# A change to a kernel

A Trainium2 kernel in raw Bass. Each change is traced through the code before it is run; then its result is given, and at the end why.

## The inputs

From the reference program:

~~~python
kernel_name = 'mk_seq_preln_d1_jaxref_r8_cdaf72'
_drawn_inputs = setup_inputs
def setup_inputs(seed: int=0):
    np.random.seed(seed)
    _w = jnp.asarray
    def _L0_attn_setup():
        import jax, jax.numpy as jnp
        import numpy as np
        E = 128
        H = 16
        HD = E // H
        MAX_REL = 20
        key = jax.random.key(seed)
        ks = jax.random.split(key, 12)
        B, S = (4, 128)
        def lin_w(k):
            return jax.random.normal(k, (E, E), dtype=jnp.float32) * (1.0 / np.sqrt(E))
        return {'hidden_states': jax.random.normal(ks[0], (B, S, E), dtype=jnp.float32), 'Wq': lin_w(ks[1]), 'bq': jnp.zeros((E,), jnp.float32), 'Wk': lin_w(ks[2]), 'bk': jnp.zeros((E,), jnp.float32), 'Wv': lin_w(ks[3]), 'bv': jnp.zeros((E,), jnp.float32), 'Wo': lin_w(ks[4]), 'bo': jnp.zeros((E,), jnp.float32), 'rel_k': jax.random.uniform(ks[5], (2 * MAX_REL + 1, HD), jnp.float32, -0.24, 0.24), 'rel_v': jax.random.uniform(ks[6], (2 * MAX_REL + 1, HD), jnp.float32, -0.24, 0.24)}
    _L0_attn_in = _L0_attn_setup()
    def _L0_ffn_setup():
        import jax, jax.numpy as jnp
        import numpy as np
        DIM = 128
        HIDDEN = 384
        SCALE = 1.0 / 127.0
        def _dequant(w_int, dtype):
            return w_int.astype(dtype) * jnp.asarray(SCALE, dtype)
        key = jax.random.key(seed)
        k_x, k_g, k_u, k_d = jax.random.split(key, 4)
        x = jax.random.normal(k_x, (4, 256, DIM), dtype=jnp.float32)
        w_gate = jax.random.randint(k_g, (HIDDEN, DIM), -127, 128, dtype=jnp.int32)
        w_up = jax.random.randint(k_u, (HIDDEN, DIM), -127, 128, dtype=jnp.int32)
        w_down = jax.random.randint(k_d, (DIM, HIDDEN), -127, 128, dtype=jnp.int32)
        return {'x': x, 'w_gate': w_gate, 'w_up': w_up, 'w_down': w_down}
    _L0_ffn_in = _L0_ffn_setup()
    _d = {'L0_attn_hidden_states': _L0_attn_in['hidden_states'], 'L0_attn_Wq': _L0_attn_in['Wq'], 'L0_attn_bq': _L0_attn_in['bq'], 'L0_attn_Wk': _L0_attn_in['Wk'], 'L0_attn_bk': _L0_attn_in['bk'], 'L0_attn_Wv': _L0_attn_in['Wv'], 'L0_attn_bv': _L0_attn_in['bv'], 'L0_attn_Wo': _L0_attn_in['Wo'], 'L0_attn_bo': _L0_attn_in['bo'], 'L0_attn_rel_k': _L0_attn_in['rel_k'], 'L0_attn_rel_v': _L0_attn_in['rel_v'], 'L0_ffn_w_gate': _L0_ffn_in['w_gate'], 'L0_ffn_w_up': _L0_ffn_in['w_up'], 'L0_ffn_w_down': _L0_ffn_in['w_down']}
    _x0 = _d['L0_attn_hidden_states']
    _d['L0_attn_hidden_states'] = jax.random.normal(jax.random.fold_in(jax.random.key(seed), 1), (16, 512, 128), dtype=_x0.dtype)
    del _x0
    return _d
def setup_inputs(seed=0):
    import zlib
    import numpy as np
    out = dict(_drawn_inputs(seed))
    spreads = {'L0_attn_bq': (0.0, 0.53),
     'L0_attn_bk': (0.0, 0.8),
     'L0_attn_bv': (0.0, 0.1),
     'L0_attn_bo': (0.0, 0.1)}
    factors = {'L0_attn_rel_k': 2.784}
    for name, (base, spread) in spreads.items():
        noise = np.random.default_rng([zlib.crc32(name.encode()), seed]).standard_normal(out[name].shape)
        drawn = base * np.exp(spread * noise) if base else spread * noise
        out[name] = jnp.asarray(drawn.astype(out[name].dtype))
    for name, factor in factors.items():
        out[name] = (out[name] * factor).astype(out[name].dtype)
    return out
~~~

## The kernel

This version passes the check below. Parts that the changes do not touch are left out, as marked.

~~~python
from contextlib import ExitStack
import numpy as np
import concourse.bass as bass
from concourse import mybir
F32 = mybir.dt.float32
BF16 = mybir.dt.bfloat16
I32 = mybir.dt.int32
ALU = mybir.AluOpType
ACT = mybir.ActivationFunctionType
AX_X, AX_XY = mybir.AxisListType.X, mybir.AxisListType.XY
ONES_BF16 = float(np.array([0x3F803F80], np.uint32).view(np.float32)[0])
P = 128
B, S, E = 16, 512, 128
H, HD = 16, 8
REL = 20
NREL = 2 * REL + 1
T = S // P
U = B * T
F = 384
FC = F // P
EPS = 1e-5
SLOTS = 6
K_SLOT = {0: (0, 3, 5), 1: (1, 4), 2: (2,)}
# ... lines 24 to 39 stand in the diff
NQ4 = 4
ZLO_0 = P + REL - QB
ZLO_W = ZLO_0 + P
ZHI_0 = -QB
ZHI_W = ZHI_0 + REL + P
EXT_0 = 176
EXT = 2 * EXT_0 + 1
VW = 2 * T * H * V16
VGW = VW + 4 * T * H
def bc(ap, axis, n):
    ap = ap.unsqueeze(axis)
    shape = list(ap.shape)
    shape[axis] = n
    return ap.to_broadcast(shape)
class At:
    def __init__(self, it, c, per, total):
        self.it, self.c, self.per, self.total = it, c, per, total
        self.fixed = isinstance(it, int)
    def plus(self, n):
        return At(self.it, self.c + n, self.per, self.total)
    def count(self, each=1, extra=0):
        return self.it * (self.per * each) + (self.c * each + extra)
    def even(self, n):
        return self.it * (self.per // (2 * n)) + self.c // (2 * n)
    def exists(self):
        return not self.fixed or 0 <= self.it * self.per + self.c < self.total
    def since(self, n):
        return not self.fixed or self.it * self.per + self.c >= n
# ... lines 68 to 75 left out
class Memory:
    def __init__(self, nc, ctx):
        self.nc, self.ctx = nc, ctx
    def sb(self, name, shape, dt=F32):
        return self.ctx.enter_context(self.nc.sbuf_tensor(name, shape, dt))
    def ps(self, name, shape, dt=F32):
        return self.ctx.enter_context(self.nc.psum_tensor(name, shape, dt))
    def sem(self, name):
        return self.ctx.enter_context(self.nc.semaphore(name))
def setup_constants(nc, m, k, d):
    s_ld, s_id, s_z, s_vg, s_v = (m.sem("su_" + n) for n in ("loaded", "pool", "zero", "values", "vector"))
    ones = m.sb("su_ones", [P, P])
# ... lines 88 to 98 left out
    def toeplitz_k(dst, width, origin):
        for j in range(QB):
            src = bass.AP(d["rkx"].tensor, EXT_0 - origin - j, [[0, SLOTS], [EXT, HD], [1, width]])
            loads.append((dst[QROW * j:QROW * j + OPR, :], src))
    def toeplitz_v(dst, nq, first):
        src = bass.AP(d["rvx"].tensor, (EXT_0 + first) * HD, [[HD, P], [1, nq * HD]])
# ... lines 105 to 119 left out
    with nc.Block() as block:
        @block.sync
        def _(sp):
            sp.wait_ge(s_z, 1)
            for dst, src in loads:
                sp.dma_start(dst, src).then_inc(s_ld, 16)
        @block.gpsimd
        def _(pool):
            n = 0
            def link(ins):
                nonlocal n
                n += 1
                ins.then_inc(s_id, 1)
                pool.wait_ge(s_id, n)
# ... lines 134 to 137 left out
            for b in range(WR):
                w = k["wmask"][b * WB * HD:(b + 1) * WB * HD, :]
                link(nc.gpsimd.affine_select(out=w, in_=ones[b * WB * HD:(b + 1) * WB * HD, 0:WB], compare_op=ALU.is_ge, fill=0.0,
                                             base=-HD * (WB - 1), pattern=[[HD, WB]], channel_multiplier=1))
                link(nc.gpsimd.affine_select(out=w, in_=w, compare_op=ALU.is_ge, fill=0.0,
# ... lines 143 to 157 stand in the diff
        @block.vector
        def _(dve):
            n = 0
            def link(ins):
                nonlocal n
                n += 1
                ins.then_inc(s_v, 1)
                dve.wait_ge(s_v, n)
# ... lines 166 to 173 stand in the diff
            link(nc.vector.tensor_scalar(z[:, ZLO_W:], z[:, ZLO_W:], rkj[:, 1:2], None, ALU.subtract))
            for part in range(PARTS):
                link(nc.vector.tensor_copy(zp[:, :], z[:, :]))
# ... lines 177 to 188 left out
                link(nc.vector.tensor_tensor(k["bv2"][:, side, :].rearrange("p (h d) -> p h d", d=HD),
                                             bvb[:, :].rearrange("p (h d) -> p h d", d=HD),
                                             bc(rvb[:, side, :], 1, H), ALU.add))
# ... lines 192 to 209 left out
        ins = nc.vector.bn_stats(tmp["st"][:, t, :], x[:, t, :])
# ... lines 211 to 213 left out
        ins = nc.vector.bn_aggr(tmp["mv"][:, t, :], tmp["st"][:, t, :])
    ins.then_inc(s_var, 1)
def inverse_deviation(nc, pool, k, tmp, at, s_var, s_eps, s_rstd):
    pool.wait_ge(s_var, at.count(1, 1))
    nc.gpsimd.tensor_tensor(tmp["std"][:, :], tmp["mv"][:, :, 1], k["eps"][:, 0:1].to_broadcast([P, T]), ALU.add).then_inc(s_eps, 1)
    pool.wait_ge(s_eps, at.count(1, 1))
    nc.gpsimd.tensor_tensor(tmp["rstd"][:, :], tmp["std"][:, :], k["root"][:, 0:1].to_broadcast([P, T]), ALU.pow).then_inc(s_rstd, 1)
def layernorm_rows(nc, x, xn, tmp):
    for t in range(T):
        ins = nc.vector.tensor_scalar(xn[:, t, :], x[:, t, :], tmp["mv"][:, t, 0:1], tmp["rstd"][:, t:t + 1],
                                      ALU.subtract, ALU.mult)
    return ins
# ... lines 226 to 237 stand in the diff
    xnT = m.sb("a_xnT", [P, S])
    QF = [m.sb(f"a_qf{p}", [P, S]) for p in range(2)]
    PB = [m.sb(f"a_parts{p}", [P, 2, PARTS, S], BF16) for p in range(2)]
    VT = k["vg"]
    VR = [m.sb(f"a_vr{p}", [P, S]) for p in range(2)]
# ... lines 243 to 249 left out
    PR = [m.ps(f"a_pr{p}", [P, 2, S]) for p in range(2)]
# ... lines 251 to 256 left out
    def at0(c):
        return At(0, c, 2, B)
    with nc.Block() as block:
        @block.sync
        def _(sp):
            def load_x(at):
                sp.dma_start(X[at.c % 2][:, :, :],
                             d["x"][bass.ds(at.count(), 1)].rearrange("o (t p) e -> p (o t) e", p=P)).then_inc(x_in[at.c % 2], 16)
            load_x(at0(0))
            load_x(at0(1))
            def step(at):
# ... lines 268 to 274 left out
                v, guard = (d[n][bass.ds(at.count(), 1)].rearrange("o p t -> p (o t)") for n in ("v", "guard"))
# ... lines 276 to 353 left out
        def _(act):
            def rows(at):
# ... lines 356 to 359 left out
            def part(at, n, part, bank):
# ... lines 361 to 403 left out
        def _(dve):
            def linker(at, done):
                def link(ins):
                    nonlocal done
                    done += 1
                    ins.then_inc(s["dv"], 1)
                    dve.wait_ge(s["dv"], at.count(NLINK, done))
# ... lines 411 to 413 left out
                def link(ins):
                    ins.then_inc(s["stats"], 1)
                    dve.wait_ge(s["stats"], at.count(1, 1))
# ... lines 417 to 426 left out
            def step(at):
# ... lines 428 to 435 left out
                nc.vector.tensor_tensor(dr[:, :], pd[:, :], db[:, 0, :], ALU.subtract).then_inc(s["dsplit"], 1)
# ... lines 437 to 451 left out
            run(dve, step, 2, B)
def stage_attend(nc, m, k, d):
# ... lines 454 to 483 stand in the diff
        return abs(t - i) <= 1
    def blocks(t, i, g):
# ... lines 486 to 497 stand in the diff
            def load_v(at):
                p = (at.c // T) % 2
                batch = bass.ds(at.it * 2 + at.c // T, 1)
                sp.dma_start(VR[p][:, :], d["v"][batch].rearrange("o p c -> (o p) c")).then_inc(v_in[p], 16)
                sp.dma_start(VG[p][:, VW:], d["guard"][batch].rearrange("o p c -> (o p) c")).then_inc(v_in[p], 16)
            def guard_rows(at):
                sp.wait_ge(s["mt_copied"], at.count(1, 1))
# ... lines 505 to 512 stand in the diff
            guard_rows(at0(0))
            def unit(at):
# ... lines 515 to 521 stand in the diff
                    sp.dma_start(d["xo"][bass.ds(at.count(1, -2), 1)].rearrange("o p c -> (o p) c"), XN[at.c % 2][:, :])\
                        .then_inc(xo_out[at.c % 2], 16)
                if at.plus(1).exists():
                    guard_rows(at.plus(1))
# ... lines 526 to 528 left out
                sp.dma_start(d["xo"][u], XN[u % 2][:, :]).then_inc(xo_out[u % 2], 16)
            for p in range(2):
# ... lines 531 to 599 stand in the diff
                if t == 0 and at.since(1):
# ... lines 601 to 634 stand in the diff
                pe.wait_ge(s["mp_ready"], at.count(1, 1))
                nc.tensor.transpose(MIB, NP[:, :, :].rearrange("p c h -> p (c h)"), idb[:, :]).then_inc(s["mt_ready"], 1)
            def output_transposes(at):
                pe.wait_ge(s["xt_ready"], at.count(1, 1))
                for g in range(NQ4):
                    ins = nc.tensor.transpose(MI[:, g * P:(g + 1) * P], XT[:, g * P:(g + 1) * P], k["ident"][:, :])
# ... lines 641 to 658 stand in the diff
                        if c == 1:
# ... lines 660 to 695 stand in the diff
        def _(act):
            def exponentials(at, c):
# ... lines 698 to 714 stand in the diff
                    act.wait_ge(s["m_out"], at.count(16))
                nc.scalar.copy(MT[:, :], MI[0:6 * H, 0:P // 2].bitcast(BF16)).then_inc(s["mt_copied"], 1)
            def output_copy(at):
                act.wait_ge(s["pv_ready"], at.count(1, 1))
                if at.since(1):
                    act.wait_ge(s["xtt_ready"], at.count(1))
                nc.scalar.copy(XT[:, :], PV[:, :]).then_inc(s["xt_ready"], 1)
            guard_copy(at0(0))
# ... lines 723 to 731 stand in the diff
        @block.vector
# ... lines 733 to 766 stand in the diff
                dve.wait_ge(s["xtt_ready"], at.count(1, 1))
                v = MI[:, :].rearrange("p (n c) -> p n c", c=32)
                nc.vector.reciprocal(RD[:, :], v[:, :, HD]).then_inc(s["rd"], 1)
                dve.wait_ge(s["rd"], at.count(1, 1))
                if at.since(2):
                    dve.wait_ge(xo_out[at.c % 2], at.even(1) * 16)
# ... lines 773 to 798 stand in the diff
    XNT = [m.sb(f"c_xnT{p}", [P, S]) for p in range(2)]
    xn, fin, aT = m.sb("c_xn", [P, T, E]), m.sb("c_fin", [P, T, E]), m.sb("c_aT", [P, S])
    sg, hh = m.sb("c_sg", [P, FC, S]), m.sb("c_hh", [P, FC, S])
    tmp = {"st": m.sb("c_st", [P, T, 6]), "mv": m.sb("c_mv", [P, T, 2]), "std": m.sb("c_std", [P, T]),
           "rstd": m.sb("c_rstd", [P, T]), "gap": m.sb("c_gap", [P, 1])}
    pA, pT, py, po = (m.ps(f"c_p{n}", [P, S]) for n in ("a", "t", "y", "o"))
# ... lines 805 to 809 left out
    def at0(c):
        return At(0, c, 2, B)
    with nc.Block() as block:
        @block.sync
        def _(sp):
            def load(at):
                p = at.c % 2
                sp.dma_start(XA[p][:, :, :], d["xo"][bass.ds(at.count(T), T)].rearrange("t p e -> p t e")).then_inc(x_in[p], 16)
                sp.dma_start(X[p][:, :, :], d["x"][bass.ds(at.count(), 1)].rearrange("o (t p) e -> p (o t) e", p=P)).then_inc(x_in[p], 16)
            load(at0(0))
            load(at0(1))
            def step(at):
# ... lines 822 to 825 left out
                sp.dma_start(d["out"][bass.ds(at.count(), 1)].rearrange("o (t p) e -> p (o t) e", p=P), fin[:, :, :]).then_inc(s["out"], 16)
# ... lines 827 to 829 left out
        def _(pool):
            def biased(at):
                x = X[at.c % 2]
                pool.wait_ge(x_in[at.c % 2], at.even(1) * 32 + 32)
                nc.gpsimd.tensor_tensor(x[:, :, :], x[:, :, :], bc(k["bo"][:, :], 1, T), ALU.add).then_inc(s["xb"], 1)
# ... lines 835 to 928 left out
        def _(dve):
# ... lines 930 to 937 left out
                def link(ins):
                    ins.then_inc(s["dv"], 1)
                    dve.wait_ge(s["dv"], at.count(1, 1))
# ... lines 941 to 946 left out
            def hidden(at, c):
# ... lines 948 to 951 left out
                nc.vector.tensor_tensor(hh[:, c, :], sg[:, c, :], PU[(at.c * FC + c) % 2][:, :], ALU.mult).then_inc(s["hid"], 1)
            residual(at0(0))
            normalise(at0(0))
            def step(at):
# ... lines 956 to 966 left out
                nc.vector.tensor_tensor(fin[:, :, :], po[:, :].rearrange("p (t e) -> p t e", t=T), X1[at.c % 2][:, :, :],
                                        ALU.add).then_inc(s["fin"], 1)
            run(dve, step, 2, B)
def program(nc, d):
# ... lines 971 to 974 left out
    with ExitStack() as keep:
        m = Memory(nc, keep)
        k = {"ident": m.sb("ident", [P, P]), "wmask": m.sb("wmask", [P, WB]),
             "red": m.sb("red", [P, WR, V16]), "z": m.sb("z", [P, ZLO_W + ZHI_W], BF16),
             "tvd": m.sb("tvd", [P, P * HD]), "tvm": m.sb("tvm", [P, CW * HD]), "tvp": m.sb("tvp", [P, CW * HD]),
             "wq": m.sb("wq", [P, P]), "wk": m.sb("wk", [P, P]), "wv": m.sb("wv", [P, P]), "wo": m.sb("wo", [P, P]),
             "bq": m.sb("bq", [P, 1]), "bk0": m.sb("bk0", [P, 1]), "relend": m.sb("relend", [P, H]),
             "bv2": m.sb("bv2", [P, 2, P]), "bo": m.sb("bo", [P, P]), "relbd": m.sb("relbd", [P, 2, H * REL], BF16),
             "wg": m.sb("wg", [P, F]), "wu": m.sb("wu", [P, F]), "wd": m.sb("wd", [P, FC, P]),
# ... lines 984 to 991 stand in the diff
            with ExitStack() as ctx:
                stage(nc, Memory(nc, ctx), k, d)
def kernel(**inputs):
# ... lines 995 to 1001 left out
    arrays = {
# ... lines 1003 to 1007 left out
        "rkj": np.tile(rel_k[[0, NREL - 1]].T, (SLOTS, 1)),
# ... lines 1009 to 1019 left out
~~~

## The check

Each version is built for the chip and then run in the instruction-level simulator with its race detector on. The run must end, and the outputs must be finite and agree with the reference within bounds. A version can fail by a data race, a semaphore race, a deadlock, NaN or inf, wrong values, a read of memory that it has not written, or a refusal by the build. The simulator fills memory that was never written with NaN and refuses most reads of bytes that still belong to an earlier tile. The race detector takes semaphore waits and drains, with what follows from them, as order. Queue order serves between TensorE's matmuls and transposes, except in the row-tile case below; on another engine it does not order a compute instruction's write after an earlier compute instruction's read, whatever the distance. It also counts as data races, when nothing orders them, two engines on one PSUM bank and 32-partition quadrant, reads included; two matmuls from different row tiles of one tiling mode into one bank and quadrant; and two Pool instructions in which different Q7 cores both read or both write the same 16 partitions, the cores being counted from each operand's start partition. A wait on an engine's compute instruction covers its earlier compute instructions. Most reads of SBUF or PSUM bytes last written under another tensor's name are refused, padding included.

## Change 1, to the kernel above

~~~diff
--- before.py
+++ after.py
@@ -24,16 +24,20 @@
 Q_SLOT = {0: (0, 1, 2), 1: (3, 4), 2: (5,)}
 PARTS = 3
 OPR = SLOTS * HD
-GROW = 96
+HALF = 64
+HP = P // HALF
+HH = H // HP
+GROW = OPR
 DROW = GROW + 3
 ROWS = DROW + 3
 HG = 8
 NG = H // HG
 SUB = T * NG
+NBANK = 3
 QB = 2
 QROW = 64
 QROWS = QROW * (QB - 1) + OPR
-WB = 8
+WB = 4
 WR = P // (WB * HD)
 CW = -(-REL // WB) * WB
 V16 = 16
@@ -143,15 +147,10 @@
                                              base=HD * WB - 1, pattern=[[-HD, WB]], channel_multiplier=-1))
             link(nc.gpsimd.memset(k["red"][:, :, :], 0.0))
             for p in range(2):
-                nc.gpsimd.memset(k["q"][p][:, :, :].rearrange("p h t -> p (h t)").bitcast(F32), 0.0)
                 nc.gpsimd.memset(k["qd"][p][:, :, :].rearrange("p h t -> p (h t)").bitcast(F32), 0.0)
                 nc.gpsimd.memset(k["vg"][p][:, 0:VW], 0.0).then_inc(s_vg, 1)
         @block.scalar
         def _(act):
-            act.wait_ge(s_id, 1)
-            for lo, hi, value in ((0, GROW, 0.0), (GROW, P, 1.0)):
-                nc.scalar.activation(k["k"][1][lo:hi, :, :].rearrange("p h t -> p (h t)"),
-                                     ones[lo:hi, 0:1].to_broadcast([hi - lo, H * S]), ACT.Copy, scale=value)
             act.wait_ge(s_ld, 16 * len(loads))
             for dst, src in ((k["wg"][:, :], wgi[:, :]), (k["wu"][:, :], wui[:, :]), (k["wd"][:, :, :], wdi[:, :, :])):
                 nc.scalar.activation(dst, src, ACT.Copy, scale=float(np.float32(1.0 / 127.0)))
@@ -166,8 +165,9 @@
             for tile in (z, rkj, slot):
                 ins = nc.vector.memset(tile[:, :], 0.0)
             ins.then_inc(s_z, 1)
-            nc.vector.memset(k["k"][0][0:GROW, :, :], 0.0)
-            nc.vector.memset(k["k"][0][GROW:P, :, :].rearrange("p h t -> p (h t)").bitcast(F32), ONES_BF16)
+            for p in range(2):
+                nc.vector.memset(k["k"][p][:, :, :].rearrange("p h t -> p (h t)").bitcast(F32), ONES_BF16)
+                nc.vector.memset(k["q"][p][:, :, :].rearrange("p h t -> p (h t)").bitcast(F32), 0.0)
             dve.wait_ge(s_ld, 16 * len(loads))
             dve.wait_ge(s_id, 3 + 2 * WR + 1)
             link(nc.vector.tensor_scalar(z[:, 0:ZLO_W], z[:, 0:ZLO_W], rkj[:, 0:1], None, ALU.subtract))
@@ -226,12 +226,15 @@
 def load_score_operands(sp, k, d, batch, p):
     for name, dst, slots_of in (("kop", k["k"][p], K_SLOT), ("qop", k["q"][p], Q_SLOT)):
         for part, slots in slots_of.items():
-            src = d[name][bass.ds(batch, 1), part].rearrange("o (d h) t -> (o d) h t", h=H)
-            if name == "qop":
-                sp.dma_start(dst[slots[0] * HD:(slots[-1] + 1) * HD, :, :], bc(src, 0, len(slots))).then_inc(k["kq_in"][p], 16)
-            else:
-                for n in slots:
-                    sp.dma_start(dst[n * HD:(n + 1) * HD, :, :], src).then_inc(k["kq_in"][p], 16)
+            src = d[name][bass.ds(batch, 1), part].rearrange("o (d hh hp) t -> hp (o d) hh t", hp=HP, hh=HH)
+            for hp in range(HP):
+                row = HALF * hp
+                if name == "qop":
+                    sp.dma_start(dst[row + slots[0] * HD:row + (slots[-1] + 1) * HD, :, :],
+                                 bc(src[hp], 0, len(slots))).then_inc(k["kq_in"][p], 16)
+                else:
+                    for n in slots:
+                        sp.dma_start(dst[row + n * HD:row + (n + 1) * HD, :, :], src[hp]).then_inc(k["kq_in"][p], 16)
 def stage_project(nc, m, k, d):
     X = [m.sb(f"a_x{p}", [P, T, E]) for p in range(2)]
     xn = m.sb("a_xn", [P, T, E])
@@ -454,30 +457,33 @@
     K, Q, VG = k["k"], k["q"], k["vg"]
     QD = k["qd"]
     PR = [m.sb(f"b_p{p}", [P, T, H, P]) for p in range(2)]
-    WM = m.sb("b_wm", [P, 2, P // (2 * WR * WB), H, WB])
+    WM = m.sb("b_wm", [P, P // (WR * WB), H, WB])
     VR = [m.sb(f"b_vr{p}", [P, S]) for p in range(2)]
     XT = m.sb("b_xt", [P, NQ4 * P])
     XN = [m.sb(f"b_xn{p}", [P, E]) for p in range(2)]
     RD = m.sb("b_rd", [P, H])
     MX = [m.sb(f"b_mx{p}", [P, H]) for p in range(2)]
-    nm, r1, r2 = (m.sb(f"b_{n}", [P, H]) for n in ("nm", "r1", "r2"))
+    nm, r1 = (m.sb(f"b_{n}", [P, H]) for n in ("nm", "r1"))
     NP = m.sb("b_np", [P, 6, H], BF16)
     MT = m.sb("b_mt", [6 * H, P], BF16)
     idb = m.sb("b_idb", [P, P], BF16)
-    SC = [m.ps(f"b_s{p}", [P, 2, S]) for p in range(2)]
-    PA = [m.ps(f"b_a{p}", [P, S]) for p in range(2)]
+    SC = [m.ps(f"b_s{n}", [P, S]) for n in range(NBANK)]
+    PA = [m.ps(f"b_a{n}", [P, S]) for n in range(NBANK)]
     PV = m.ps("b_pv", [P, NQ4 * P])
     MI = m.ps("b_mi", [P, S])
-    names = ("init", "a_ready", "a_used", "s_ready", "p_ready", "w_ready", "w_masked", "pv_ready", "xt_ready", "rd",
+    names = ("init", "a_ready", "a_used", "half", "s_ready", "p_ready", "w_ready", "w_masked", "pv_ready", "xt_ready", "rd",
              "mp_ready", "mt_ready", "mt_copied", "xtt_ready", "norm", "m_out", "m_in", "xo_out0", "xo_out1",
-             "qd_ready", "v_ready", "dv", "v_in0", "v_in1")
+             "qd_ready", "v_ready", "guard", "v_in0", "v_in1")
     s = {n: m.sem("b_s_" + n) for n in names}
     v_in, xo_out = ([s[f"{n}{p}"] for p in range(2)] for n in ("v_in", "xo_out"))
     kq_in = k["kq_in"]
-    NKQ = PARTS + SLOTS
-    MCH = 6
+    NKQ = HP * (PARTS + SLOTS)
+    NGD = 3
+    NQD = HP * QB
     SCALE = float(1.0 / np.sqrt(np.float32(HD)))
     PER = 2 * T
+    LEAD = 2
+    UB = 2 * SUB
     def at0(c):
         return At(0, c, PER, U)
     def window(t, i):
@@ -486,12 +492,15 @@
         half = P // QB // 2
         near = {0: range(half * g, half * (g + 1)), -1: range(REL // QB), 1: range((P - REL) // QB, P // QB)}
         return near.get(t - i, range(0))
-    def row_heads(i, c):
-        other = (32, 48, 56, 40, 56, 24, 24, 40)
-        scores = [(2 if n // NG == i else 1) * H + len(blocks(n // NG, i, n % NG)) for n in range(SUB)]
-        work = np.cumsum([0] + [a + b for a, b in zip(scores, other)])
-        first, last = (int(round(H * w / work[-1])) for w in work[c:c + 2])
-        return range(first, last)
+    def halves_done(at, c):
+        done = [sum(window(t, i) for t in range(T)) * NG for i in range(T)]
+        here = sum(window(n // NG, at.c % T) for n in range(c + 1))
+        return at.it * (PER // T * sum(done)) + (at.c // T * sum(done) + sum(done[:at.c % T]) + here)
+    def bank_of(at, n):
+        return (at.c * UB + n) % NBANK
+    def freed(at, n):
+        n += at.c * UB
+        return at.it * (PER * UB) + (n - NBANK + 1 if n >= NBANK else 0)
     with nc.Block() as block:
         @block.sync
         def _(sp):
@@ -505,8 +514,9 @@
                 sp.dma_start(d["gt"][at.c % 2], MT[:, :]).then_inc(s["m_out"], 16)
                 sp.wait_ge(s["m_out"], at.count(16, 16))
                 p, i = (at.c // T) % 2, at.c % T
-                sp.dma_start(Q[p][GROW:ROWS, :, i * P:(i + 1) * P], d["gt"][at.c % 2].rearrange("(c h) q -> c h q", h=H))\
-                    .then_inc(s["m_in"], 16)
+                src = d["gt"][at.c % 2].rearrange("(c hh hp) q -> hp c hh q", hp=HP, hh=HH)
+                for hp in range(HP):
+                    sp.dma_start(Q[p][HALF * hp + GROW:HALF * hp + ROWS, :, i * P:(i + 1) * P], src[hp]).then_inc(s["m_in"], 16)
             load_v(at0(0))
             load_score_operands(sp, k, d, 1, 1)
             load_v(at0(T))
@@ -515,7 +525,7 @@
                 if at.c % T == 0 and at.since(T) and at.plus(T).exists():
                     sp.wait_ge(s["s_ready"], at.count(SUB))
                     load_score_operands(sp, k, d, at.it * 2 + at.c // T + 1, (at.c // T + 1) % 2)
-                    sp.wait_ge(s["w_ready"], at.count(2))
+                    sp.wait_ge(s["w_ready"], at.count(1))
                     load_v(at.plus(T))
                 if at.since(2):
                     sp.wait_ge(s["norm"], at.count(1, -1))
@@ -531,69 +541,119 @@
                 sp.wait_ge(xo_out[p], 16 * U // 2)
         @block.gpsimd
         def _(pool):
-            def unit(at):
+            def guard_parts(at):
                 p, i = (at.c // T) % 2, at.c % T
-                one = bc(k["one"][0:OPR, 0:1].to_broadcast([OPR, H]), 2, P // QB)
+                def link(n, ins):
+                    ins.then_inc(s["guard"], 1)
+                    pool.wait_ge(s["guard"], at.count(NGD, n))
+                pool.wait_ge(s["a_used"], at.count(H, H))
+                if i == 0:
+                    pool.wait_ge(v_in[p], (at.even(T) + 1) * 32)
+                if at.since(1):
+                    pool.wait_ge(s["mt_ready"], at.count(1))
+                nc.gpsimd.tensor_tensor(NP[:, 3:6, :], VG[p][:, VW + T * H:VGW].rearrange("p (c t h) -> p c t h", c=3, t=T)[:, :, i, :],
+                                        bc(k["one"][:, 0:1].to_broadcast([P, H]), 1, 3), ALU.mult)
+                link(1, nc.gpsimd.tensor_tensor(nm[:, :], MX[at.c % 2][:, :], VG[p][:, VW + i * H:VW + (i + 1) * H], ALU.subtract))
+                link(2, nc.gpsimd.tensor_tensor(NP[:, 0, :], nm[:, :], k["one"][:, 0:1].to_broadcast([P, H]), ALU.mult))
+                nc.gpsimd.tensor_tensor(r1[:, :], nm[:, :], NP[:, 0, :], ALU.subtract)
+                link(3, nc.gpsimd.tensor_tensor(NP[:, 1, :], nm[:, :], NP[:, 0, :], ALU.subtract))
+                nc.gpsimd.tensor_tensor(NP[:, 2, :], r1[:, :], NP[:, 1, :], ALU.subtract).then_inc(s["mp_ready"], 1)
+            def query_blocks(at):
+                p, i = (at.c // T) % 2, at.c % T
                 if i == 0:
                     pool.wait_ge(kq_in[p], (at.even(T) + 1) * (16 * NKQ))
                 if at.since(2):
                     pool.wait_ge(s["s_ready"], at.count(SUB, -SUB))
                 if i == 1:
                     pool.wait_ge(s["v_ready"], at.it * 2 + (at.c // T + 1))
-                for j in range(QB):
-                    src = Q[p][0:OPR, :, i * P + j:(i + 1) * P:QB]
-                    ins = nc.gpsimd.tensor_tensor(QD[at.c % 2][QROW * j:QROW * j + OPR, :, j:P:QB], src, one, ALU.mult)
-                ins.then_inc(s["qd_ready"], 1)
-                if i == 0:
-                    pool.wait_ge(s["qd_ready"], at.count(1, 1))
-                    pool.wait_ge(v_in[p], (at.even(T) + 1) * 32)
-                    for side in range(2):
-                        v = VG[p][:, side * VW // 2:(side + 1) * VW // 2].rearrange("p (t h c) -> p t h c", t=T, h=H)
-                        ins = nc.gpsimd.tensor_tensor(v[:, :, :, 0:HD], VR[p][:, :].rearrange("p (t h d) -> p t h d", t=T, h=H),
-                                                      bc(k["bv2"][:, side, :].rearrange("p (h d) -> p h d", h=H), 1, T), ALU.add)
-                    ins.then_inc(s["v_ready"], 1)
+                pool.wait_ge(s["mp_ready"], at.count(1, 1))
+                for hp in range(HP):
+                    one = bc(k["one"][HALF * hp:HALF * hp + OPR, 0:1].to_broadcast([OPR, HH]), 2, P // QB)
+                    for j in range(QB):
+                        src = Q[p][HALF * hp:HALF * hp + OPR, :, i * P + j:(i + 1) * P:QB]
+                        dst = QD[at.c % 2][QROW * j:QROW * j + OPR, :, :].rearrange("p (hh hp) t -> p hp hh t", hp=HP)[:, hp, :, j:P:QB]
+                        nc.gpsimd.tensor_tensor(dst, src, one, ALU.mult).then_inc(s["qd_ready"], 1)
+                        pool.wait_ge(s["qd_ready"], at.count(NQD, hp * QB + j + 1))
+            def values(at):
+                p = (at.c // T) % 2
+                pool.wait_ge(v_in[p], (at.even(T) + 1) * 32)
+                for side in range(2):
+                    v = VG[p][:, side * VW // 2:(side + 1) * VW // 2].rearrange("p (t h c) -> p t h c", t=T, h=H)
+                    ins = nc.gpsimd.tensor_tensor(v[:, :, :, 0:HD], VR[p][:, :].rearrange("p (t h d) -> p t h d", t=T, h=H),
+                                                  bc(k["bv2"][:, side, :].rearrange("p (h d) -> p h d", h=H), 1, T), ALU.add)
+                ins.then_inc(s["v_ready"], 1)
+            guard_parts(at0(0))
+            def unit(at):
+                query_blocks(at)
+                if at.c % T == 0:
+                    values(at)
+                if at.plus(1).exists():
+                    guard_parts(at.plus(1))
             run(pool, unit, PER, U)
         @block.tensor
         def _(pe):
-            def row_scores(at, heads):
+            def row_pair(at, hh, bank):
                 p, i = (at.c // T) % 2, at.c % T
-                if at.c % T == 0 and heads[0] == 0:
-                    pe.wait_ge(kq_in[p], (at.even(T) + 1) * (16 * NKQ))
-                for h in heads:
-                    if at.since(1) or h >= 2:
-                        pe.wait_ge(s["a_used"], at.count(H, h - 1))
-                    nc.tensor.matmul(PA[h % 2][:, :], Q[p][0:GROW, h, i * P:(i + 1) * P], K[p][0:GROW, h, :],
+                for hp in range(HP):
+                    r = slice(HALF * hp, HALF * hp + OPR)
+                    nc.tensor.matmul(PA[(bank + hp) % NBANK][:, :], Q[p][r, hh, i * P:(i + 1) * P], K[p][r, hh, :],
                                      start=True, stop=True).then_inc(s["a_ready"], 1)
+            def row_pair_ahead(at, hh):
+                v = at.plus(LEAD)
+                if v.c % T == 0 and hh == 0:
+                    pe.wait_ge(kq_in[(v.c // T) % 2], (v.even(T) + 1) * (16 * NKQ))
+                pe.wait_ge(s["a_used"], freed(at, 2 * hh + 1) + LEAD * H)
+                row_pair(v, hh, bank_of(at, 2 * hh))
+            def head_scores(at, c, hp, n, opens):
+                t, g, i, p = c // NG, c % NG, at.c % T, (at.c // T) % 2
+                rows = DROW if t <= i else ROWS
+                r = slice(HALF * hp, HALF * hp + rows)
+                out = SC[bank_of(at, 2 * c + n)]
+                if t == i:
+                    hhs, w, q0, col = range(HH), 32, 64 * g + 32 * n, lambda hh: (2 * hh + hp) * 32
+                elif window(t, i):
+                    hhs, w, q0, col = range(HH // NG * g, HH // NG * (g + 1)), 64, 64 * n, lambda hh: (2 * hh + hp - HG * g) * 64
+                else:
+                    hhs, w, q0, col = range(HH // NG * g, HH // NG * (g + 1)), P, 0, lambda hh: (hh - HH // NG * g) * P
+                return [(out[:, col(hh):col(hh) + w], K[p][r, hh, t * P:(t + 1) * P],
+                         Q[p][r, hh, i * P + q0:i * P + q0 + w], opens and hh == hhs[0]) for hh in hhs]
+            def both_halves(at, c, banks, opens):
+                halves = [head_scores(at, c, hp, banks[hp], opens) for hp in range(HP)]
+                for pair in zip(*halves):
+                    for o, lhs, rhs, first in pair:
+                        ins = nc.tensor.matmul(o, lhs, rhs, start=first, stop=True, skip_group_check=True)
+                return ins
+            def relative_scores(at, c):
+                t, g, i = c // NG, c % NG, at.c % T
+                if c == NG * max(i - 1, 0):
+                    pe.wait_ge(s["qd_ready"], at.count(NQD, NQD))
+                heads, nq = (range(H), 32) if t == i else (range(HG * g, HG * g + HG), 64)
+                for b in blocks(t, i, g):
+                    x0 = (ZLO_0 if t <= i else ZLO_W + ZHI_0) + (t - i) * P - QB * b
+                    out = SC[bank_of(at, 2 * c + QB * b // nq % 2)]
+                    o = out[:, :].rearrange("p (h q) -> p h q", q=nq)[:, :, QB * b % nq:QB * b % nq + QB]
+                    ins = nc.tensor.matmul(o, k["z"][0:QROWS, x0:x0 + P],
+                                           QD[at.c % 2][0:QROWS, heads[0]:heads[-1] + 1, b * QB:(b + 1) * QB],
+                                           start=False, stop=True, skip_group_check=True)
+                return ins
             def scores(at, c):
-                t, g, i, p = c // NG, c % NG, at.c % T, (at.c // T) % 2
-                out = SC[c % 2]
-                if at.since(1) or c >= 2:
-                    pe.wait_ge(s["p_ready"], at.count(SUB, c - 1))
+                t, i = c // NG, at.c % T
+                ahead = at.plus(LEAD).exists()
+                if at.since(1) or c >= 1:
+                    pe.wait_ge(s["p_ready"], freed(at, 2 * c + 1))
                 if c == 0:
-                    pe.wait_ge(s["m_in"], at.count(16, 16))
-                rows = DROW if t <= i else ROWS
-                for h in range(H) if t == i else range(HG * g, HG * g + HG):
-                    lhs, hh = K[p][0:rows, h, t * P:(t + 1) * P], h % HG
-                    if t == i:
-                        pieces = [(n, h * 32, 32, 64 * g + 32 * n) for n in range(2)]
-                    elif window(t, i):
-                        pieces = [(n, hh * 64, 64, 64 * n) for n in range(2)]
-                    else:
-                        pieces = [(hh // 4, hh % 4 * P, P, 0)]
-                    for n, col, width, q0 in pieces:
-                        ins = nc.tensor.matmul(out[:, n, col:col + width], lhs, Q[p][0:rows, h, i * P + q0:i * P + q0 + width],
-                                               start=col == 0, stop=True, skip_group_check=True)
-                if window(t, i):
-                    if c == NG * max(i - 1, 0):
-                        pe.wait_ge(s["qd_ready"], at.count(1, 1))
-                    heads, nq = (range(H), 32) if t == i else (range(HG * g, HG * g + HG), 64)
-                    for b in blocks(t, i, g):
-                        x0 = (ZLO_0 if t <= i else ZLO_W + ZHI_0) + (t - i) * P - QB * b
-                        o = out[:, QB * b // nq % 2, :].rearrange("p (h q) -> p h q", q=nq)[:, :, QB * b % nq:QB * b % nq + QB]
-                        ins = nc.tensor.matmul(o, k["z"][0:QROWS, x0:x0 + P],
-                                               QD[at.c % 2][0:QROWS, heads[0]:heads[-1] + 1, b * QB:(b + 1) * QB],
-                                               start=False, stop=True, skip_group_check=True)
-                ins.then_inc(s["s_ready"], 1)
+                    pe.wait_ge(s["m_in"], at.count(32, 32))
+                if not window(t, i):
+                    if ahead:
+                        row_pair_ahead(at, c)
+                    both_halves(at, c, (0, 1), True).then_inc(s["s_ready"], 1)
+                    return
+                both_halves(at, c, (0, 1), True).then_inc(s["half"], 1)
+                if ahead:
+                    row_pair_ahead(at, c)
+                pe.wait_ge(s["half"], halves_done(at, c))
+                both_halves(at, c, (1, 0), False)
+                relative_scores(at, c).then_inc(s["s_ready"], 1)
             def value_products(at, t):
                 i, p = at.c % T, (at.c // T) % 2
                 v = VG[p][:, 0:VW].rearrange("p (s t h c) -> p s t h c", s=2, t=T, h=H)
@@ -601,34 +661,32 @@
                     pe.wait_ge(s["xt_ready"], at.count(1))
                 if t == 0 and i == 0:
                     pe.wait_ge(s["v_ready"], at.it * 2 + (at.c // T + 1))
-                pe.wait_ge(s["p_ready"], at.count(SUB, NG * (t + 1)))
+                pe.wait_ge(s["p_ready"], at.count(UB, 2 * NG * (t + 1)))
                 for g in range(H // NQ4):
                     for a in range(NQ4):
                         h = NQ4 * a + g
                         nc.tensor.matmul(PV[32 * a:32 * a + V16, g * P:(g + 1) * P], v[:, 0 if t <= i else 1, t, h, :],
                                          PR[at.c % 2][:, t, h, :], start=(t == 0 and g == 0), stop=True,
                                          skip_group_check=True)
-            def relative_values(at, half):
+            def relative_values(at):
                 i = at.c % T
-                for n in range(P // (2 * WB)):
-                    qb = half * P // (2 * WB) + n
-                    jobs = [(i, k["tvd"], P - WB - WB * qb)]
-                    if i > 0 and qb < CW // WB:
-                        jobs.append((i - 1, k["tvm"], CW - WB - WB * qb))
-                    if i < T - 1 and qb >= (P - CW) // WB:
-                        jobs.append((i + 1, k["tvp"], P - WB - WB * qb))
-                    r0, grp = (n % WR) * WB * HD, n // WR
-                    for j, (t, tab, q0) in enumerate(jobs):
-                        ins = nc.tensor.matmul(MI[r0:r0 + WB * HD, grp * H * WB:(grp + 1) * H * WB],
-                                               tab[:, q0 * HD:(q0 + WB) * HD], PR[at.c % 2][:, t, :, qb * WB:(qb + 1) * WB],
-                                               start=j == 0, stop=j == len(jobs) - 1)
+                jobs = [(qb, i, k["tvd"], P - WB - WB * qb) for qb in range(P // WB)]
+                if i > 0:
+                    jobs += [(qb, i - 1, k["tvm"], CW - WB - WB * qb) for qb in range(CW // WB)]
+                if i < T - 1:
+                    jobs += [(qb, i + 1, k["tvp"], P - WB - WB * qb) for qb in range((P - CW) // WB, P // WB)]
+                for n, (qb, t, tab, q0) in enumerate(jobs):
+                    r0, grp = qb % WR * WB * HD, qb // WR
+                    ins = nc.tensor.matmul(MI[r0:r0 + WB * HD, grp * H * WB:(grp + 1) * H * WB],
+                                           tab[:, q0 * HD:(q0 + WB) * HD], PR[at.c % 2][:, t, :, qb * WB:(qb + 1) * WB],
+                                           start=n < WR, stop=True, skip_group_check=True)
                 ins.then_inc(s["w_ready"], 1)
             def relative_value_sums(at):
-                pe.wait_ge(s["w_masked"], at.count(2, 2))
+                pe.wait_ge(s["w_masked"], at.count(1, 1))
                 for b in range(WR):
                     for a in range(NQ4):
                         o = PV[32 * a:32 * a + V16, :].rearrange("p (h g b q) -> p h g b q", h=NQ4, b=WR, q=WB)[:, :, :, b, :]
-                        w = WM[:, :, :, NQ4 * a:NQ4 * a + NQ4, :].rearrange("p c g h q -> p h (c g) q")
+                        w = WM[:, :, NQ4 * a:NQ4 * a + NQ4, :].rearrange("p g h q -> p h g q")
                         ins = nc.tensor.matmul(o, k["red"][:, b, :], w, start=False, stop=True, skip_group_check=True)
                 ins.then_inc(s["pv_ready"], 1)
             def guard_transpose(at):
@@ -641,18 +699,19 @@
                 ins.then_inc(s["xtt_ready"], 1)
             MIB = MI[0:6 * H, 0:P // 2].bitcast(BF16)
             pe.wait_ge(s["init"], 1)
-            row_scores(at0(0), range(H))
-            guard_transpose(at0(0))
-            row_scores(at0(1), range(H))
+            pe.wait_ge(kq_in[0], 16 * NKQ)
+            for u in range(LEAD):
+                for hh in range(HH):
+                    n = H * u + 2 * hh
+                    if n >= 2:
+                        pe.wait_ge(s["a_used"], n - 1)
+                    row_pair(at0(u), hh, n)
+                if u == 0:
+                    guard_transpose(at0(0))
             def unit(at):
                 before = at.plus(-1)
                 for c in range(SUB):
-                    heads = row_heads(at.c % T, c) if at.plus(2).exists() else ()
-                    if heads:
-                        row_scores(at.plus(2), heads[:1])
                     scores(at, c)
-                    if heads[1:]:
-                        row_scores(at.plus(2), heads[1:2])
                     if before.exists():
                         if c == 0:
                             value_products(before, T - 1)
@@ -660,36 +719,29 @@
                             if at.since(2):
                                 pe.wait_ge(s["norm"], at.count(1, -1))
                             else:
-                                pe.wait_ge(s["mt_copied"], 2)
-                            relative_values(before, 0)
+                                pe.wait_ge(s["mt_copied"], 1)
+                            relative_values(before)
                         if c == 2:
-                            pe.wait_ge(s["w_masked"], before.count(2, 1))
-                            relative_values(before, 1)
-                        if c == 3:
                             relative_value_sums(before)
-                    if c == 3 and at.plus(1).exists():
+                    if c == 2 and at.plus(1).exists():
                         if not at.since(1):
                             pe.wait_ge(s["mt_copied"], 1)
                         guard_transpose(at.plus(1))
+                    if c == 3 and before.exists():
+                        if at.plus(1).exists():
+                            pe.wait_ge(s["mt_copied"], at.count(1, 2))
+                        output_transposes(before)
                     if c == 4:
-                        if before.exists():
-                            if at.plus(1).exists():
-                                pe.wait_ge(s["mt_copied"], at.count(1, 2))
-                            output_transposes(before)
                         value_products(at, 0)
                     if c == 5:
                         value_products(at, 1)
                     if c == 7:
                         value_products(at, 2)
-                    if heads[2:]:
-                        row_scores(at.plus(2), heads[2:])
             run(pe, unit, PER, U)
             end = at0(U - 1)
             value_products(end, T - 1)
             pe.wait_ge(s["norm"], U - 1)
-            relative_values(end, 0)
-            pe.wait_ge(s["w_masked"], 2 * U - 1)
-            relative_values(end, 1)
+            relative_values(end)
             relative_value_sums(end)
             output_transposes(end)
         @block.scalar
@@ -698,17 +750,20 @@
                 t, g, i = c // NG, c % NG, at.c % T
                 act.wait_ge(s["s_ready"], at.count(SUB, c + 1))
                 if c == 0 and at.since(2):
-                    act.wait_ge(s["w_ready"], at.count(2, -2))
-                out = PR[at.c % 2][:, t, HG * g:HG * g + HG, :]
-                if t == i:
-                    src = SC[c % 2][:, :, :].rearrange("p c (h q) -> p c h q", h=H)
-                    out = PR[at.c % 2][:, t, :, 64 * g:64 * g + 64].rearrange("p h (c q) -> p c h q", c=2)
-                elif window(t, i):
-                    src = SC[c % 2][:, :, :].rearrange("p c (h q) -> p c h q", h=HG)
-                    out = out.rearrange("p h (c q) -> p c h q", c=2)
-                else:
-                    src = SC[c % 2][:, :, :].rearrange("p c (h q) -> p (c h) q", q=P)
-                nc.scalar.activation(out, src, ACT.Exp, scale=SCALE).then_inc(s["p_ready"], 1)
+                    act.wait_ge(s["w_ready"], at.count(1, -1))
+                for n in range(2):
+                    src = SC[bank_of(at, 2 * c + n)][:, :]
+                    if t == i:
+                        src = src.rearrange("p (h q) -> p h q", h=H)
+                        q0 = 64 * g + 32 * n
+                        out = PR[at.c % 2][:, t, :, q0:q0 + 32]
+                    elif window(t, i):
+                        src = src.rearrange("p (h q) -> p h q", h=HG)
+                        out = PR[at.c % 2][:, t, HG * g:HG * (g + 1), 64 * n:64 * (n + 1)]
+                    else:
+                        src = src.rearrange("p (h q) -> p h q", q=P)
+                        out = PR[at.c % 2][:, t, HG * g + n:HG * (g + 1):HP, :]
+                    nc.scalar.activation(out, src, ACT.Exp, scale=SCALE).then_inc(s["p_ready"], 1)
             def guard_copy(at):
                 act.wait_ge(s["mt_ready"], at.count(1, 1))
                 if at.since(1):
@@ -723,9 +778,9 @@
             def unit(at):
                 for c in range(SUB):
                     exponentials(at, c)
-                    if c == 3 and at.plus(-1).exists():
+                    if c == 2 and at.plus(-1).exists():
                         output_copy(at.plus(-1))
-                    if c == 3 and at.plus(1).exists():
+                    if c == 2 and at.plus(1).exists():
                         guard_copy(at.plus(1))
             run(act, unit, PER, U)
             output_copy(at0(U - 1))
@@ -733,34 +788,19 @@
         def _(dve):
             nc.vector.memset(PV[:, :], 0.0)
             nc.vector.tensor_copy(idb[:, :], k["ident"][:, :]).then_inc(s["init"], 1)
-            def row_max(at, heads):
-                for h in heads:
+            def row_max(at, hh, bank):
+                for hp in range(HP):
+                    h = 2 * hh + hp
                     dve.wait_ge(s["a_ready"], at.count(H, h + 1))
-                    nc.vector.reduce_max(MX[at.c % 2][:, h:h + 1], PA[h % 2][:, :], AX_X).then_inc(s["a_used"], 1)
-            def link(at, n, ins):
-                ins.then_inc(s["dv"], 1)
-                dve.wait_ge(s["dv"], at.count(MCH - 1, n))
-            def guard_parts(at):
-                p, i = (at.c // T) % 2, at.c % T
-                dve.wait_ge(s["a_used"], at.count(H, H))
-                if i == 0:
-                    dve.wait_ge(v_in[p], (at.even(T) + 1) * 32)
-                if at.since(1):
-                    dve.wait_ge(s["mt_ready"], at.count(1))
-                g = VG[p][:, VW + i * H:VW + (i + 1) * H]
-                nc.vector.tensor_copy(NP[:, 3:6, :], VG[p][:, VW + T * H:VGW].rearrange("p (c t h) -> p c t h", c=3, t=T)[:, :, i, :])
-                link(at, 1, nc.vector.scalar_tensor_tensor(out=nm[:, :], in0=MX[at.c % 2][:, :], scalar=-1.0, in1=g,
-                                                           op0=ALU.mult, op1=ALU.subtract))
-                link(at, 2, nc.vector.tensor_copy(NP[:, 0, :], nm[:, :]))
-                link(at, 3, nc.vector.tensor_tensor(r1[:, :], nm[:, :], NP[:, 0, :], ALU.subtract))
-                link(at, 4, nc.vector.tensor_copy(NP[:, 1, :], r1[:, :]))
-                link(at, 5, nc.vector.tensor_tensor(r2[:, :], r1[:, :], NP[:, 1, :], ALU.subtract))
-                nc.vector.tensor_copy(NP[:, 2, :], r2[:, :]).then_inc(s["mp_ready"], 1)
-            def keep_values(at, half):
-                dve.wait_ge(s["w_ready"], at.count(2, half + 1))
+                    if h == 0 and at.since(2):
+                        dve.wait_ge(s["guard"], at.count(NGD, 1 - 2 * NGD))
+                    nc.vector.tensor_reduce(MX[at.c % 2][:, h:h + 1], PA[(bank + hp) % NBANK][:, :], AX_X, ALU.max,
+                                            negate=True).then_inc(s["a_used"], 1)
+            def keep_values(at):
+                dve.wait_ge(s["w_ready"], at.count(1, 1))
                 if at.since(1):
                     dve.wait_ge(s["pv_ready"], at.count(1))
-                nc.vector.tensor_tensor(WM[:, half, :, :, :].rearrange("p g h q -> p (g h) q"),
+                nc.vector.tensor_tensor(WM[:, :, :, :].rearrange("p g h q -> p (g h) q"),
                                         MI[:, :].rearrange("p (n q) -> p n q", q=WB),
                                         bc(k["wmask"][:, :], 1, S // WB), ALU.mult).then_inc(s["w_masked"], 1)
             def normalise(at):
@@ -773,26 +813,22 @@
                 xn = XN[at.c % 2][:, :].rearrange("p (a g d) -> p g a d", a=NQ4, d=HD)
                 nc.vector.tensor_tensor(xn, MI[:, :].rearrange("p (g a c) -> p g a c", g=NQ4, a=NQ4)[:, :, :, 0:HD],
                                         bc(RD[:, :].rearrange("p (g a) -> p g a", g=NQ4), 3, HD), ALU.mult).then_inc(s["norm"], 1)
-            row_max(at0(0), range(H))
-            guard_parts(at0(0))
-            row_max(at0(1), range(H))
+            for u in range(LEAD):
+                for hh in range(HH):
+                    row_max(at0(u), hh, H * u + 2 * hh)
             def unit(at):
                 before = at.plus(-1)
-                if at.plus(1).exists():
-                    guard_parts(at.plus(1))
                 for c in range(SUB):
-                    heads = row_heads(at.c % T, c) if at.plus(2).exists() else ()
-                    row_max(at.plus(2), heads[:2])
+                    if at.plus(LEAD).exists():
+                        row_max(at.plus(LEAD), c, bank_of(at, 2 * c))
                     if before.exists():
-                        if c in (1, 2):
-                            keep_values(before, c - 1)
-                        if c == 4:
+                        if c == 1:
+                            keep_values(before)
+                        if c == 3:
                             normalise(before)
-                    row_max(at.plus(2), heads[2:])
             run(dve, unit, PER, U)
             end = at0(U - 1)
-            keep_values(end, 0)
-            keep_values(end, 1)
+            keep_values(end)
             normalise(end)
 def stage_output(nc, m, k, d):
     XA, X, X1 = ([m.sb(f"c_{n}{p}", [P, T, E]) for p in range(2)] for n in ("xa", "x", "x1"))
@@ -984,8 +1020,8 @@
              "eps": m.sb("eps", [P, 1]), "root": m.sb("root", [P, 1]), "one": m.sb("one", [P, 1]),
              "minus": m.sb("minus", [P, P], BF16),
              "kq_in": [m.sem(f"kq_in{p}") for p in range(2)],
-             "k": [m.sb(f"k{p}", [P, H, S], BF16) for p in range(2)],
-             "q": [m.sb(f"q{p}", [P, H, S], BF16) for p in range(2)],
+             "k": [m.sb(f"k{p}", [P, HH, S], BF16) for p in range(2)],
+             "q": [m.sb(f"q{p}", [P, HH, S], BF16) for p in range(2)],
              "qd": [m.sb(f"qd{p}", [P, H, P], BF16) for p in range(2)],
              "vg": [m.sb(f"vg{p}", [P, VGW]) for p in range(2)]}
         for stage in (setup_constants, stage_project, stage_attend, stage_output):
~~~

### Trace

1. Hunks in order.
- Constants: HALF=64, HP=2, HH=8, GROW=48, DROW=51, ROWS=54, NBANK=3, WB=4, so WR=128/(4·8)=4 and CW=20.
- Setup: Pool no longer clears `q`; ScalarE no longer fills `k[1]`; VectorE fills both `k` with ones and both `q` with zero.
- `load_score_operands`: heads split over two partition halves, 2·(6+3)=18 DMAs on `kq_in`.
- Attend memory: `WM` 4-D, `SC` and `PA` three single banks each, semaphores `half` and `guard`, NKQ=18, NGD=3, NQD=4, UB=16; helpers `halves_done`, `bank_of`, `freed`.
- Sync: two guard DMAs on `m_in`; `w_ready` counts once per unit.
- Pool: `guard_parts` moved from VectorE, `query_blocks`, `values`.
- TensorE: row-tiled `row_pair`, `both_halves`, `relative_scores`, one-pass `relative_values`, new prologue and order.
- ScalarE: two Exp per step; copies at c==2.
- VectorE: negated `tensor_reduce`, one `keep_values`, `normalise` at c==3.
- `k`, `q` become [128, 8, 512].

2. Space and loop periodicity. PSUM: 3 `SC` + 3 `PA` + `PV` + `MI` = 8 banks of [128,512] fp32, exactly the eight. `bank_of` uses only `at.c`; one loop trip moves 8·16=128 banks, and 128 mod 3 = 2. `freed` answers this: for n<3 it returns `at.it*128`, everything of earlier trips, so the restart at bank 0 is covered.

3. Setup. WR=4: `affine_select` runs on 32-partition slices starting at 0, 32, 64, 96, input `ones` and output `wmask` at the same start, each linked. `base=-HD*(WB-1)` follows WB. VectorE waits `s_id >= 3+2*4+1 = 12`: three left-out links, eight selects, the `red` memset. The three earlier links are in left-out lines. Guard rows now sit at 48..53 and 112..117; `k` holds ones there, and DMAs overwrite only rows 0..47 and 64..111.

4. Row tiles in `PA`. `row_pair` writes hp=0 (row tile 0) to `bank` and hp=1 (row tile 64) to `bank+1`. Prologue n=2 uses banks 2 and 0; head 1 used bank 1, head 0 bank 0; wait `a_used >= 1` covers head 0. n=4: banks 1, 2, last read for heads 1 and 2... head 3 used bank 0, head 2 bank 2; wait 3 covers heads 0..2. Steady state, at.c=0, hh=0: `freed(1)=0`, +32 covers the prologue. hh=1: banks 2, 0, `freed(3)=1`, wait 33 covers the first steady read (bank 0). VectorE's `row_max` uses the same `bank_of(at, 2*c)`.

5. Row tiles in `SC`. Step c writes banks 2c, 2c+1 (mod 3), last holding indices 2c−3 and 2c−2; `p_ready >= freed(2c+1) = 2c−1` covers both. In a window step, the first pass puts hp=0 in n=0 and hp=1 in n=1; the swapped pass waits `half`. Counts: windows per i are 2,3,3,2, times NG gives 4,6,6,4 =20; at.c=0, c=0 waits 1, c=3 waits 4; at.c=1, c=0 waits 5. These match one increment per window step. `start` falls once per bank; the later matmuls of `both_halves` hit fresh columns and overwrite, since the Trainium skill, "PSUM — Partial Sum Buffer", states that a matmul without the first flag overwrites where the bit is clear. Columns: hp=0 even heads, hp=1 odd, both banks filled after two passes.

6. Does `relative_scores` meet the swapped pass in a bank? The swapped pass has row tile 64 (K=51 or 54, M=128) writing bank n=0, and `relative_scores` follows with no wait, writing with `z[0:112]`. K=112 needs the full 128-row mode, a different tiling mode from the 64-row tiles, and the check counts only row tiles of one tiling mode. Queue order serves there.

7. `MI` and `relative_values`. Outputs are 32 partitions at r0=0,32,64,96, 64 columns per group, 8 groups = 512. `start=n<4` clears each quadrant once; the tvm/tvp jobs accumulate on columns already written. At c==1 of unit 1, `before` exists, `since(2)` is false, and the wait is `mt_copied >= 1`. In unit 0 at c==2, `guard_transpose(1)` wrote `MI`, and ScalarE's `guard_copy(1)` reads `MI[0:96, 0:64]`; its increment is `mt_copied` number 2. Does another wait cover it? ScalarE issues `guard_copy(1)` after exponentials c=2 of unit 0, before c=3. TensorE in unit 0 waits `p_ready >= 12` for `value_products(at, 2)`, Exp of c=5, later on ScalarE than the copy. A wait on an engine's compute instruction covers its earlier compute instructions, so this closes.

8. Other `MI` users. `guard_transpose(at+1)` at c==2 follows `relative_value_sums`, which waits `w_masked`, so VectorE's read is done. `output_transposes` waits `mt_copied >= c+2`. `normalise` waits `xtt_ready`, so it follows the copy.

9. Pool `guard_parts`, the sequence moved from VectorE. Link 1 covers the `NP[3:6]` write and `nm`; link 2 covers `NP[0]`; `r1` and `NP[1]` precede link 3; `NP[2]` follows. `r1` is rewritten next unit after `query_blocks` waits `mp_ready >= c+1`, the read of `r1` in `guard_parts(c)`. In unit u the order is `query_blocks(u)`, then `guard_parts(u+1)`, so that wait covers it. `nm = MX − g` with `MX` negated equals −max − g as before. VectorE rewrites `MX` after `guard >= 3c−5`, link 1 of unit c−2. All operands start at partition 0 with 128 partitions, so cores agree.

10. Pool core rule in `query_blocks`. Cores count from each operand's start partition. With hp=1, `src` and `one` start at 64: core 0 reads partitions 64..79 of `Q` and `k["one"]`. Each instruction is followed by a `qd_ready` wait, so the four are ordered among themselves, and the wait on `mp_ready` orders them after `guard_parts`. After the last wait come `values` and `guard_parts(u+1)`, which read `one` with core 4 on 64..79; the fourth `qd_ready` wait precedes them. `values` at i==0 has no wait before `guard_parts`, but both use start 0 throughout. The i==1 wait on `v_ready` is also present. Inputs `src` and `one` share a start partition in every case.

11. `Q` guard rows. The guard DMA writes rows 48..53 and 112..117 of block i; `row_pair` and Pool read only 48 rows per half, so no overlap. `m_in` waits 32(c+1) while the next unit's pair could be in flight: `guard_rows(c+1)` needs `mt_copied >= c+2`, which needs `guard_transpose(c+1)`, issued after the c==0 wait on TensorE. The wait cannot be met by the wrong increments. Head mapping `(c hh hp)` gives h=2hh+hp, matching `NP` columns.

12. Deadlock. `guard_parts(u+1)` needs `a_used >= 16(u+2)`, finished during unit u−1. `relative_scores` needs `qd_ready` of u, which needs only `s_ready` of u−2 and `mp_ready`. VectorE `keep_values` at c==1 needs `w_ready` from TensorE c==1, whose `row_pair_ahead` needs reads up to index 0 only. ScalarE at c==2 needs `pv_ready` and `mt_ready`, both issued at TensorE c==2; TensorE c==3 waits `p_ready >= 5`, issued before those copies. Operand reload waits `s_ready` through unit u−1, after Pool's reads of that batch via `qd_ready`. No cycle appears.

13. Weighing. No certain fault was found. The riskiest new access is the pair of row tiles sharing `SC` banks, closed by `pe.wait_ge(s["half"], halves_done(at, c))`; next is the unguarded `relative_scores` after the swapped pass, which rests on the tiling modes differing. The `red` table for WR=4 is built in left-out lines. The version is expected to pass, with a data race the likeliest failure otherwise.

Verdict before the run: it passes the check (chance of passing: 62 in 100).

### Result

The version passed the check.

## Why change 1 passed

A near version failed with a data race:

~~~text
PsumBankConflict: PSUM bank conflict (core 0): PE WRITE(b_s1) and the earlier PE WRITE(b_s1) both use PSUM bank 1, partitions 0-31, and nothing orders them: the earlier instruction is PE instruction #433 and engine PE is only synchronized with PE instructions through #417. PSUM collision: two Tensor Engine matmuls from different row tiles (stationary operands at SBUF partitions 64 and 0, tiling mode 64x128) write the same PSUM bank quadrant (partitions 0-127 and 0-127) without ordering. The PE array runs different row tiles of one tiling mode concurrently; on trn2 this is NRT error 1004 (PSUM_COLLISION) at 4 or more fp32 columns per matmul and silently wrong sums at 1-2 columns.
[cut]
~~~

From that version to this one (the hunks that bear on the fault; 5 others are left out):

~~~diff
--- before.py
+++ after.py
@@ -472,5 +472,5 @@
     PV = m.ps("b_pv", [P, NQ4 * P])
     MI = m.ps("b_mi", [P, S])
-    names = ("init", "a_ready", "a_used", "s_ready", "p_ready", "w_ready", "w_masked", "pv_ready", "xt_ready", "rd",
+    names = ("init", "a_ready", "a_used", "half", "s_ready", "p_ready", "w_ready", "w_masked", "pv_ready", "xt_ready", "rd",
              "mp_ready", "mt_ready", "mt_copied", "xtt_ready", "norm", "m_out", "m_in", "xo_out0", "xo_out1",
              "qd_ready", "v_ready", "guard", "v_in0", "v_in1")
@@ -492,4 +493,8 @@
         near = {0: range(half * g, half * (g + 1)), -1: range(REL // QB), 1: range((P - REL) // QB, P // QB)}
         return near.get(t - i, range(0))
+    def halves_done(at, c):
+        done = [sum(window(t, i) for t in range(T)) * NG for i in range(T)]
+        here = sum(window(n // NG, at.c % T) for n in range(c + 1))
+        return at.it * (PER // T * sum(done)) + (at.c // T * sum(done) + sum(done[:at.c % T]) + here)
     def bank_of(at, n):
         return (at.c * UB + n) % NBANK
@@ -642,15 +647,12 @@
                     if ahead:
                         row_pair_ahead(at, c)
-                    ins = both_halves(at, c, (0, 1), True)
-                elif ahead:
-                    both_halves(at, c, (0, 1), True)
+                    both_halves(at, c, (0, 1), True).then_inc(s["s_ready"], 1)
+                    return
+                both_halves(at, c, (0, 1), True).then_inc(s["half"], 1)
+                if ahead:
                     row_pair_ahead(at, c)
-                    both_halves(at, c, (1, 0), False)
-                    ins = relative_scores(at, c)
-                else:
-                    both_halves(at, c, (0, 1), True)
-                    relative_scores(at, c)
-                    ins = both_halves(at, c, (1, 0), False)
-                ins.then_inc(s["s_ready"], 1)
+                pe.wait_ge(s["half"], halves_done(at, c))
+                both_halves(at, c, (1, 0), False)
+                relative_scores(at, c).then_inc(s["s_ready"], 1)
             def value_products(at, t):
                 i, p = at.c % T, (at.c // T) % 2
~~~

The most fragile place is a window step of `scores`, where `both_halves(at, c, (0, 1), True)` and `both_halves(at, c, (1, 0), False)` put both row tiles (stationary `K` at partitions 0 and 64) into each of two `SC` banks. The rule comes from the Trainium skill, "PSUM — Partial Sum Buffer": different row tiles may not use one bank at once, and software must order them. The message states the same, and queue order does not count there.

The line that keeps it right is `pe.wait_ge(s["half"], halves_done(at, c))`, fed by `.then_inc(s["half"], 1)` on the last matmul of the first pass. For at.c=0, c=0 it waits 1.

Where `ahead` holds, the near version had only `row_pair_ahead` between the two passes. At at.c=0, c=0 the banks are `b_s0` and `b_s1`; the first pass writes `b_s1` from partition 64, the swapped pass from partition 0. That fits the message: two PE writes to `b_s1`, partitions 64 and 0, mode 64x128, #433 beyond the synchronized #417. The message names no source lines, so this pair is likely, not stated. The `a_used` wait in `row_pair_ahead` follows VectorE reads of `PA`, not the first pass.

`relative_scores` follows the swapped pass with no wait on that pass; the simulator accepted it, and the chip is not run.

The trace in hindsight. Step 5 decided it, with `half` counts 4, 6, 6, 4 and waits 1, 4, 5, all recounted correct (assuming left-out `run` steps `at.c` as printed). Step 4 holds: for n=4, banks 1 and 2 were last used by heads 1 and 2, and wait 3 covers both. Step 10 is loose in "`values` and `guard_parts(u+1)`, which read `one`": `values` reads `VR` and `bv2`, and only `guard_parts` reads `one`. Step 12 is false in "needs only `s_ready` of u−2 and `mp_ready`": `query_blocks` also waits `kq_in` at i==0 and `v_ready` at i==1. Step 6 says `relative_scores` "follows with no wait", but at `c == NG * max(i - 1, 0)` it waits `qd_ready`; that wait is on Pool and does not cover the swapped pass. Step 6 also inferred the 128-row mode for K=112; the result settles it for the checker alone. Steps 3 and 13 rested on left-out lines (three links, the `red` table); the pass settles both.

To carry over. When a change splits matmuls over row tiles (stationary operands at partitions 0 and 64), list for each PSUM bank and quadrant which tile writes it, and check for a wait on TensorE itself that covers the earlier matmul, or an explicit drain, wherever the tile changes within a bank and quadrant in one tiling mode; unrelated matmuls in between do not order them.
